# A change to a kernel

A Trainium2 kernel in Tile. Each change is traced through the code before it is run; then its result is given, and at the end why.

## The inputs

The reference program's inputs, by name, type and shape:

~~~text
x: float32 [3125, 256]
src: int32 [103125]
dst: int32 [103125]
L0_gnn_W_rel: float32 [256, 512]
L0_gnn_b_rel: float32 [512]
L0_gnn_W_root: float32 [256, 512]
L0_gnn_W_ih: float32 [2048, 512]
L0_gnn_W_hh: float32 [2048, 512]
L0_gnn_b_ih: float32 [2048]
L0_gnn_b_hh: float32 [2048]
L0_gnn_W_fc: float32 [512, 256]
L0_gnn_b_fc: float32 [256]
L0_mix_kln_weight: float32 [8, 1, 32]
L0_mix_kln_bias: float32 [8, 1, 32]
L0_mix_vln_weight: float32 [8, 1, 32]
L0_mix_vln_bias: float32 [8, 1, 32]
L0_ffn_Wr: float32 [256, 8]
L0_ffn_br: float32 [8]
L0_ffn_ln_g: float32 [8, 256]
L0_ffn_ln_b: float32 [8, 256]
L0_ffn_W1: float32 [8, 256, 1024]
L0_ffn_b1: float32 [8, 1024]
L0_ffn_W2: float32 [8, 1024, 256]
L0_ffn_b2: float32 [8, 256]
~~~

## The kernel

This version passes the check below.

~~~python
from contextlib import ExitStack
import concourse.bass as bass
import concourse.tile as tile
from concourse import mybir
from concourse.bass import ds
from concourse.masks import make_identity
from concourse._compat import with_exitstack
F32 = mybir.dt.float32
I32 = mybir.dt.int32
BF16 = mybir.dt.bfloat16
F32R = mybir.dt.float32r
AF = mybir.ActivationFunctionType
OP = mybir.AluOpType
AX = mybir.AxisListType
N = 3125
C = 256
P = 126
T = 25
LAST = N - (T - 1) * P
NP = T * P
TQ = 4
KC = C // 128
HEADS = 8
HC = C // HEADS
DH = 512
KH = DH // 128
NE = 8
HID = 1024
KF = HID // 128
LN_EPS = 1e-5
MIX_EPS = 1e-5
D = 6
NG = NP // D
GQ = 5
GP = NG // GQ
G = 8
GE = 256
GH = GE // 128
DT = D * T
BANK = 3
BATCH = 3
AC = 252
FAR = 1 << 20
MAGIC = 12582912.0
NONE = 3e38
@with_exitstack
def gps_layer(
    ctx: ExitStack,
    tc: tile.TileContext,
    n_edges: int,
    x, src, dst,
    W_rel, b_rel, W_root, W_ihT, b_ih, b_hh, W_fc, b_fc,
    kln_w, kln_b, vln_w, vln_b,
    Wr, br, ln_g, ln_b, W1, b1, W2, b2,
    out,
):
    nc = tc.nc
    NCP = src.shape[1]
    ROWS = -(-(NP + 128) // 128) * 128
    const = ctx.enter_context(tc.tile_pool(name="const", bufs=1))
    main = ctx.enter_context(tc.tile_pool(name="main", bufs=1))
    gw = ctx.enter_context(tc.tile_pool(name="gw", bufs=1))
    stat = ctx.enter_context(tc.tile_pool(name="stat", bufs=4))
    psum = ctx.enter_context(tc.tile_pool(name="psum", bufs=1, space=bass.MemoryType.PSUM))
    dram = ctx.enter_context(tc.tile_pool(name="dram", bufs=1, space=bass.MemoryType.DRAM))
    def ps_tr():
        return psum.tile([128, 512], F32, tag="tr", name="ps_tr", bufs=2)
    def ps_mm():
        return psum.tile([128, 512], F32, tag="mm", name="ps_mm", bufs=3)
    def ps_o():
        return psum.tile([128, 512], F32, tag="o", name="ps_o", bufs=3)
    def rows_of(vec, n, parts):
        return bass.AP(tensor=vec.tensor, offset=vec.offset, ap=[[0, parts], [1, n]])
    xn_dram = dram.tile([NP, C], F32, name="xn_dram")
    agg_dram = dram.tile([ROWS, C], F32, name="agg_dram")
    src_dram = dram.tile([NCP + GH, 128], F32, name="src_dram")
    dst_dram = dram.tile([NCP + GH, 128], F32, name="dst_dram")
    xT = main.tile([128, KC, NP], F32, name="xT")
    aggT = main.tile([128, KC, NP], F32, name="aggT")
    def tiles_of(ap, t0, t1):
        return ap[t0 * P:t1 * P, :].rearrange("(t p) c -> p t c", p=P)
    def load_nodes(to):
        nc.vector.memset(to[:, T - 1, :], 0.0)
        for t in range(0, T - 1, 6):
            nc.sync.dma_start(to[:, t:t + 6, :], tiles_of(x, t, t + 6))
        nc.sync.dma_start(to[:LAST, T - 1, :], x[(T - 1) * P:N, :])
    edges = ctx.enter_context(ExitStack())
    ep = edges.enter_context(tc.tile_pool(name="edges", bufs=1))
    rowT = ep.tile([128, NG, GH], BF16, name="rowT")
    keyT = ep.tile([128, NG, GH], BF16, name="keyT")
    hi = ep.tile([P, T, C], F32R, name="hi")
    lo = ep.tile([P, T, C], F32R, name="lo")
    normed = ExitStack()
    xn = normed.enter_context(tc.tile_pool(name="norm", bufs=1)).tile([P, T, C], F32, name="xn")
    found = ExitStack()
    sp = found.enter_context(tc.tile_pool(name="find", bufs=1))
    flat = ExitStack()
    qp = flat.enter_context(tc.tile_pool(name="flat", bufs=1))
    raw = qp.tile([128, 2, NCP], I32, name="raw")
    nc.scalar.dma_start(raw[:, 0, :], dst)
    nc.scalar.dma_start(raw[:, 1, :], src)
    behind = qp.tile([128, NCP], I32, name="behind")
    nc.vector.memset(behind[96:, :], FAR)
    nc.scalar.dma_start(behind[:127, :], dst[1:, :])
    nc.scalar.dma_start(behind[127:, :NCP - 1], dst[0:1, 1:])
    firsts = sp.tile([GP, NCP], I32, name="firsts")
    nc.scalar.dma_start(firsts, dst[0:1, :].to_broadcast([GP, NCP]))
    load_nodes(xn)
    ident = const.tile([128, 128], F32, name="ident")
    make_identity(nc, ident)
    cols = const.tile([128, 128], F32, name="cols")
    nc.gpsimd.iota(cols, pattern=[[1, 128]], base=0, channel_multiplier=0,
                   allow_small_or_imprecise_dtypes=True)
    part = const.tile([128, 1], F32, name="part")
    nc.gpsimd.iota(part, pattern=[[0, 1]], base=0, channel_multiplier=1,
                   allow_small_or_imprecise_dtypes=True)
    ones = const.tile([128, 128], F32, name="ones")
    nc.vector.memset(ones, 1.0)
    eps = const.tile([128, 1], F32, name="eps")
    nc.vector.memset(eps, LN_EPS)
    def layernorm(dst_ap, src_ap):
        st = stat.tile([P, 6], F32, name="bn")
        nc.vector.bn_stats(st, src_ap)
        mv = stat.tile([P, 2], F32, name="mv")
        nc.vector.bn_aggr(mv, st)
        sd = stat.tile([P, 1], F32, name="sd")
        nc.scalar.activation(sd, mv[:, 1:2], AF.Sqrt, bias=eps[:P])
        rs = stat.tile([P, 1], F32, name="rs")
        nc.vector.reciprocal(rs, sd)
        nc.vector.tensor_scalar(dst_ap, src_ap, mv[:, 0:1], rs, op0=OP.subtract, op1=OP.mult)
    def transposed(dst_ap, srcs):
        pt = ps_tr()
        for i, s in enumerate(srcs):
            nc.tensor.transpose(pt[:, i * P:(i + 1) * P], s, ident[:P, :P])
        nc.vector.tensor_copy(dst_ap, pt[:, :len(srcs) * P])
    kvbd = const.tile([128, KC, 128], F32, name="kvbd")
    total_i = const.tile([128, 1], I32, name="total_i")
    def find():
        for i, to in ((0, dst_dram), (1, src_dram)):
            ends = qp.tile([128, NCP], F32, name="ends", bufs=2)
            nc.vector.tensor_copy(ends, raw[:, i, :])
            rows = qp.tile([128, NCP // 128 + 1, 128], F32, name="rows", bufs=2)
            nr = -(-NCP // 128)
            for r in range(0, nr, 4):
                pt = ps_tr()
                m = min(4, nr - r)
                for j in range(m):
                    w = min(128, NCP - 128 * (r + j))
                    nc.tensor.transpose(pt[:w, 128 * j:128 * j + 128],
                                        ends[:, 128 * (r + j):128 * (r + j) + w], ident)
                w = min(128, NCP - 128 * (r + m - 1))
                if w == 128:
                    nc.scalar.copy(rows[:, r:r + m, :].rearrange("p r e -> p (r e)"),
                                   pt[:, :m * 128])
                else:
                    nc.scalar.copy(rows[:, r:r + m - 1, :].rearrange("p r e -> p (r e)"),
                                   pt[:, :(m - 1) * 128])
                    nc.scalar.copy(rows[:w, r + m - 1, :], pt[:w, (m - 1) * 128:m * 128])
            nf = NCP // 128
            nc.scalar.dma_start(to[:nf * 128, :].rearrange("(r p) e -> p r e", p=128),
                                rows[:, :nf, :])
            if NCP % 128:
                nc.scalar.dma_start(to[nf * 128:NCP, :], rows[:NCP % 128, nf, :])
            tail = qp.tile([GH, 128], F32, name=f"tail{i}")
            nc.vector.memset(tail, float(FAR) if i == 0 else 0.0)
            nc.scalar.dma_start(to[NCP:, :], tail)
        wrong = const.tile([128, 2], F32, name="wrong")
        order = qp.tile([128, NCP], F32, name="order")
        nc.vector.tensor_tensor(order, raw[:, 0, :], behind, OP.is_gt)
        nc.vector.tensor_reduce(wrong[:, 0:1], order, AX.X, OP.add)
        flat.close()
        gp = found.enter_context(tc.tile_pool(name="groups", bufs=1))
        limit = sp.tile([GP, GQ], F32, name="limit")
        nc.gpsimd.iota(limit, pattern=[[D * GP, GQ]], base=0, channel_multiplier=D,
                       allow_small_or_imprecise_dtypes=True)
        below = sp.tile([GP, GQ], F32, name="below")
        scr = sp.tile([GP, NCP], F32, name="scr")
        for q in range(GQ):
            nc.vector.tensor_scalar(scr, firsts, limit[:, q:q + 1], None, op0=OP.is_lt, op1=OP.add,
                                    accum_out=below[:, q:q + 1])
        at = sp.tile([GP, GQ], F32, name="at")
        nc.vector.tensor_scalar(at, below, -1.0, 0.0, op0=OP.add, op1=OP.max)
        at_i = sp.tile([GP, GQ], I32, name="at_i")
        nc.vector.tensor_copy(at_i, at)
        near = gp.tile([GP, GQ, 128], F32, name="near")
        for q in range(GQ):
            nc.gpsimd.indirect_dma_start(
                out=near[:, q, :], out_offset=None, in_=dst_dram[:, :],
                in_offset=bass.IndirectOffsetOnAxis(ap=at_i[:, q:q + 1], axis=0))
        yield
        for q in range(GQ):
            nc.vector.tensor_scalar(scr[:, :128], near[:, q, :], limit[:, q:q + 1], None,
                                    op0=OP.is_lt, op1=OP.add, accum_out=below[:, q:q + 1])
        begin_i = sp.tile([GP, GQ], I32, name="begin_i")
        nc.vector.scalar_tensor_tensor(begin_i, at, 128.0, below, op0=OP.mult, op1=OP.add)
        g_src = gp.tile([GP, GQ, GE], F32, name="g_src")
        key = gp.tile([GP, GQ, GE], F32, name="key")
        for q in range(GQ):
            for to, of in ((key, dst_dram), (g_src, src_dram)):
                nc.gpsimd.indirect_dma_start(
                    out=to[:, q, :], out_offset=None, in_=of.rearrange("n (e o) -> (n e) o", o=1),
                    in_offset=bass.IndirectOffsetOnAxis(ap=begin_i[:, q:q + 1], axis=0))
        yield
        st_ = gp.tile([GP, GQ, GE], F32, name="st_")
        full = gp.tile([128, GQ], F32, name="full")
        nc.vector.memset(full, 0.0)
        for q in range(GQ):
            nc.vector.tensor_scalar(key[:, q, :], key[:, q, :], limit[:, q:q + 1], None,
                                    op0=OP.subtract)
        nc.vector.tensor_scalar(full[:GP], key[:, :, GE - 1], D - 0.5, None, op0=OP.is_lt)
        nc.vector.tensor_scalar(st_, g_src, -(P - 1) / 2.0, 1.0 / P, op0=OP.add, op1=OP.mult)
        nc.vector.tensor_scalar(st_, st_, MAGIC, MAGIC, op0=OP.add, op1=OP.subtract)
        nc.vector.scalar_tensor_tensor(g_src, st_, -float(P), g_src, op0=OP.mult, op1=OP.add)
        nc.vector.scalar_tensor_tensor(key, key, float(T), st_, op0=OP.mult, op1=OP.add)
        nc.vector.tensor_reduce(wrong[:, 1:2], full, AX.X, OP.add)
        pw = ps_tr()
        nc.tensor.matmul(pw[:, :2], ones, wrong, start=True, stop=True)
        total_f = const.tile([128, 1], F32, name="total_f")
        nc.vector.tensor_reduce(total_f, pw[:, :2], AX.X, OP.add)
        nc.vector.tensor_copy(total_i, total_f)
        off = const.tile([128, 1], F32, name="off")
        nc.vector.tensor_scalar(off, total_f, 1.0, float(FAR), op0=OP.min, op1=OP.mult)
        nc.vector.tensor_scalar(key, key, off[:GP], None, op0=OP.add)
        for of, to in ((g_src, rowT), (key, keyT)):
            for q in range(GQ):
                pt = ps_tr()
                for h in range(GH):
                    nc.tensor.transpose(pt[:, h * GP:(h + 1) * GP], of[:, q, h * 128:h * 128 + 128],
                                        ident[:GP, :GP])
                nc.vector.tensor_copy(to[:, q * GP:(q + 1) * GP, :],
                                      pt[:, :GH * GP].rearrange("p (h g) -> p g h", h=GH))
        found.close()
    steps = find()
    next(steps)
    nc.gpsimd.memset(aggT, 0.0)
    for t in range(T):
        layernorm(xn[:, t, :], xn[:, t, :])
        nc.scalar.copy(hi[:, t, :], xn[:, t, :])
        nc.vector.tensor_tensor(lo[:, t, :], xn[:, t, :], hi[:, t, :], OP.subtract)
        if t == 10:
            next(steps)
        if t % 5 == 4:
            nc.sync.dma_start(tiles_of(xn_dram, t - 4, t + 1), xn[:, t - 4:t + 1, :])
        if t % TQ == TQ - 1 or t == T - 1:
            t0 = t - t % TQ
            for k in range(KC):
                transposed(xT[:, k, t0 * P:(t + 1) * P],
                           [xn[:, u, 128 * k:128 * k + 128] for u in range(t0, t + 1)])
    for _ in steps:
        pass
    with normed:
        with tc.tile_pool(name="mix", bufs=2) as mp:
            TB = 5
            pkv = [ps_o() for _ in range(KC)]
            for b in range(T // TB):
                s = slice(TB * b, TB * b + TB)
                q = xn[:, s, :].rearrange("p t (h c) -> p (t h) c", c=HC)
                nh = TB * HEADS
                mean = stat.tile([P, nh], F32, name="hmean", bufs=2)
                nc.vector.tensor_reduce(mean, q, AX.X, OP.add)
                nc.vector.tensor_scalar(mean, mean, 1.0 / HC, None, op0=OP.mult)
                d = mp.tile([P, nh, HC], F32, name="d")
                nc.vector.tensor_tensor(d, q, mean[:, :, None].to_broadcast([P, nh, HC]),
                                        OP.subtract)
                sq = mp.tile([P, nh, HC], F32, name="sq", bufs=1)
                nc.scalar.activation(sq, d, AF.Square)
                std = stat.tile([P, nh], F32, name="hstd", bufs=2)
                nc.vector.tensor_reduce(std, sq, AX.X, OP.add)
                nc.scalar.activation(std, std, AF.Sqrt, scale=1.0 / (HC - 1))
                nc.vector.tensor_scalar(std, std, MIX_EPS, None, op0=OP.add)
                nc.vector.reciprocal(std, std)
                dn = mp.tile([P, TB, KC, 132], F32, name="dn")
                nc.gpsimd.memset(dn[:, :, :, 128:], 1.0)
                for h in range(KC):
                    nc.vector.tensor_tensor(
                        dn[:, :, h, :128].rearrange("p t (h c) -> p t h c", c=HC),
                        d.rearrange("p (t k h) c -> p t k h c", t=TB, k=KC)[:, :, h],
                        std.rearrange("p (t k h) -> p t k h", t=TB, k=KC)[:, :, h, :, None]
                        .to_broadcast([P, TB, HEADS // KC, HC]), OP.mult)
                for i in range(TB):
                    t = TB * b + i
                    n = P if t < T - 1 else LAST
                    for h in range(KC):
                        nc.tensor.matmul(pkv[h][:, :132], dn[:n, i, h, :128], dn[:n, i, h, :],
                                         start=(t == 0), stop=(t == T - 1))
            wcol = mp.tile([128, 2, KC], F32, name="wcol", bufs=1)
            for i, ap in enumerate((kln_w, kln_b)):
                nc.sync.dma_start(wcol[:, i, :], ap.rearrange("(k p) -> p k", p=128))
            wrow = mp.tile([128, 2, KC, 128], F32, name="wrow", bufs=1)
            for i, ap in enumerate((vln_w, vln_b)):
                nc.sync.dma_start(wrow[:, i].rearrange("p k c -> p (k c)"), rows_of(ap, C, 128))
            heads = mp.tile([128, 128], F32, name="heads", bufs=1)
            nc.vector.memset(heads, 0.0)
            for i in range(128 // HC):
                nc.vector.memset(heads[i * HC:(i + 1) * HC, i * HC:(i + 1) * HC], 1.0 / N)
            for h in range(KC):
                S = mp.tile([128, 132], F32, name="S")
                nc.vector.tensor_copy(S, pkv[h][:, :132])
                kw, kb = wcol[:, 0, h:h + 1], wcol[:, 1, h:h + 1]
                vw, vb = wrow[:, 0, h, :], wrow[:, 1, h, :]
                pt = ps_tr()
                nc.tensor.transpose(pt[:, :128], S[:, 128:129].to_broadcast([128, 128]), ident)
                kn = mp.tile([128, 128], F32, name="kn")
                nc.vector.tensor_scalar(kn, S[:, :128], kw, None, op0=OP.mult)
                nc.vector.scalar_tensor_tensor(kn, pt[:, :128], kb, kn, op0=OP.mult, op1=OP.add)
                k1 = mp.tile([128, 1], F32, name="k1")
                nc.vector.tensor_scalar(k1, kb, float(N), None, op0=OP.mult)
                nc.vector.scalar_tensor_tensor(k1, S[:, 128:129], kw, k1, op0=OP.mult, op1=OP.add)
                nc.vector.tensor_tensor(kn, kn, vw, OP.mult)
                nc.vector.scalar_tensor_tensor(kn, vb, k1, kn, op0=OP.mult, op1=OP.add)
                nc.vector.tensor_tensor(kn, kn, heads, OP.mult)
                nc.vector.tensor_tensor(kvbd[:, h, :], kn, ident, OP.add)
    total = nc.values_load(total_i[0:1, 0:1], min_val=0, max_val=128 * NCP + NG)
    with tc.If(total > 0):
        with tc.tile_pool(name="any", bufs=1) as ap_:
            zero = ap_.tile([128, C], F32, name="zero")
            nc.vector.memset(zero, 0.0)
            for i in range(ROWS // 128):
                nc.sync.dma_start(agg_dram[128 * i:128 * i + 128, :], zero)
            before = ap_.tile([128, 128], F32, name="before")
            nc.vector.tensor_scalar(before, cols, part, None, op0=OP.is_lt)
            spare = ap_.tile([128, 1], F32, name="spare")
            nc.vector.tensor_scalar(spare, part, float(NP), None, op0=OP.add)
            with tc.For_i(0, NCP, 1) as g:
                ge = ap_.tile([128, 2], I32, name="ge")
                nc.sync.dma_start(ge[:, 0:1], src[:, ds(g, 1)])
                nc.sync.dma_start(ge[:, 1:2], dst[:, ds(g, 1)])
                gd = ap_.tile([128, 1], F32, name="gd")
                nc.vector.tensor_copy(gd, ge[:, 1:2])
                real = ap_.tile([128, 1], F32, name="real")
                nc.vector.tensor_scalar(real, gd, float(N), None, op0=OP.is_lt)
                xg = ap_.tile([128, C], F32, name="xg")
                nc.gpsimd.indirect_dma_start(
                    out=xg, out_offset=None, in_=xn_dram[:, :],
                    in_offset=bass.IndirectOffsetOnAxis(ap=ge[:, 0:1], axis=0))
                pt = ps_tr()
                nc.tensor.transpose(pt[:, :128], gd.to_broadcast([128, 128]), ident)
                same = ap_.tile([128, 128], F32, name="same")
                nc.vector.tensor_scalar(same, pt[:, :128], gd, None, op0=OP.is_equal)
                po = ps_o()
                nc.tensor.matmul(po[:, :C], same, xg, start=True, stop=True)
                sums = ap_.tile([128, C], F32, name="sums")
                nc.scalar.copy(sums, po[:, :C])
                scr2 = ap_.tile([128, 128], F32, name="scr2")
                rank = ap_.tile([128, 1], F32, name="rank")
                nc.vector.scalar_tensor_tensor(scr2, same, 1.0, before, op0=OP.mult,
                                               op1=OP.mult, accum_out=rank)
                first = ap_.tile([128, 1], F32, name="first")
                nc.vector.scalar_tensor_tensor(first, rank, 0.0, real, op0=OP.is_equal, op1=OP.mult)
                to = ap_.tile([128, 1], F32, name="to")
                nc.vector.tensor_tensor(to, gd, spare, OP.subtract)
                nc.vector.tensor_tensor(to, to, first, OP.mult)
                to_i = ap_.tile([128, 1], I32, name="to_i")
                nc.vector.tensor_tensor(to_i, to, spare, OP.add)
                nc.gpsimd.indirect_dma_start(
                    out=agg_dram[:, :], out_offset=bass.IndirectOffsetOnAxis(ap=to_i, axis=0),
                    in_=sums, in_offset=None, compute_op=OP.add)
            for t0 in range(0, T, TQ):
                ts = range(t0, min(T, t0 + TQ))
                ag = ap_.tile([P, TQ, C], F32, name="ag")
                nc.sync.dma_start(ag[:, :len(ts), :], tiles_of(agg_dram, t0, t0 + len(ts)))
                for k in range(KC):
                    transposed(aggT[:, k, t0 * P:(t0 + len(ts)) * P],
                               [ag[:, i, 128 * k:128 * k + 128] for i in range(len(ts))])
    with tc.tile_pool(name="adj", bufs=2) as jp:
        two_f = jp.tile([128, DT, GH], F32, name="two_f", bufs=1)
        nc.gpsimd.iota(two_f, pattern=[[1, DT], [0, GH]], base=0, channel_multiplier=0,
                       allow_small_or_imprecise_dtypes=True)
        two = jp.tile([128, 1, DT, GH], BF16, name="two", bufs=1)
        nc.vector.tensor_copy(two[:, 0], two_f)
        def build(A, g0, n):
            hr = jp.tile([128, BATCH, P, GH], BF16, name="hr")
            hk = jp.tile([128, BATCH, DT, GH], BF16, name="hk")
            for to, of, w in ((hr, rowT, P), (hk, keyT, DT)):
                nc.vector.tensor_tensor(
                    to[:, :n], two[:, :, :w, :].to_broadcast([128, n, w, GH]),
                    of[:, g0:g0 + n, None, :].to_broadcast([128, n, w, GH]), OP.is_equal)
            for b in range(0, n, BANK):
                m = min(BANK, n - b)
                pa = ps_mm()
                for i in range(m):
                    for h in range(GH):
                        nc.tensor.matmul(pa[:P, i * DT:(i + 1) * DT], hr[:, b + i, :, h],
                                         hk[:, b + i, :, h], start=(h == 0), stop=(h == GH - 1))
                c0 = (g0 + b) * D % AC
                nc.scalar.copy(A[:, :, c0:c0 + m * D],
                               pa[:P, :m * DT].rearrange("p (d t) -> p t d", t=T))
                yield
        def whole(c):
            A = jp.tile([P, T, AC], F32R, name="A")
            g0, g1 = c * AC // D, min(NG, (c + 1) * AC // D)
            def parts():
                for g in range(g0, g1, BATCH):
                    yield from build(A, g, min(BATCH, g1 - g))
            return A, parts()
        nchunk = -(-NP // AC)
        A, parts = whole(0)
        for _ in parts:
            pass
        for c in range(nchunk):
            n = min(AC, NP - c * AC)
            nxt, parts = whole(c + 1) if c + 1 < nchunk else (None, iter(()))
            pg = [ps_o() for _ in range(KC)]
            for t in range(T):
                for k in range(KC):
                    for of in (hi, lo):
                        nc.tensor.matmul(pg[k][:, :n], of[:, t, 128 * k:128 * k + 128],
                                         A[:, t, :n], start=(t == 0 and of is hi),
                                         stop=(t == T - 1 and of is lo))
                if t % 2:
                    next(parts, None)
            for _ in parts:
                pass
            for k in range(KC):
                col = aggT[:, k, c * AC:c * AC + n]
                nc.vector.tensor_tensor(col, pg[k][:, :n], col, OP.add)
            A = nxt
    edges.close()
    late = ctx.enter_context(tc.tile_pool(name="late", bufs=1))
    base = late.tile([P, T, C], F32, name="base")
    load_nodes(base)
    bfc = late.tile([P, 1, C], F32, name="bfc")
    nc.sync.dma_start(bfc[:, 0, :], rows_of(b_fc, C, P))
    wrel = gw.tile([128, KC, DH], F32, name="wrel")
    wroot = gw.tile([128, KC, DH], F32, name="wroot")
    wih = gw.tile([128, KH, 3, DH], F32, name="wih")
    wfc = gw.tile([128, KH, C], F32, name="wfc")
    brel = gw.tile([128, KH], F32, name="brel")
    bg = gw.tile([128, 4, KH], F32, name="bg")
    bg2 = gw.tile([128, 4, KH], F32, name="bg2")
    nc.sync.dma_start(wrel, W_rel.rearrange("(k p) m -> p k m", p=128))
    nc.sync.dma_start(wroot, W_root.rearrange("(k p) m -> p k m", p=128))
    wv = W_ihT.rearrange("(k p) m -> p k m", p=128)
    for i, gate in enumerate((0, 2, 3)):
        nc.sync.dma_start(wih[:, :, i, :], wv[:, :, gate * DH:(gate + 1) * DH])
    nc.sync.dma_start(wfc, W_fc.rearrange("(k p) m -> p k m", p=128))
    nc.sync.dma_start(brel, b_rel)
    nc.sync.dma_start(bg.rearrange("p g k -> p (g k)"), b_ih)
    nc.sync.dma_start(bg2.rearrange("p g k -> p (g k)"), b_hh)
    nc.vector.tensor_tensor(bg, bg, bg2, OP.add)
    wr = gw.tile([128, KC, NE], F32, name="wr")
    nc.sync.dma_start(wr, Wr.rearrange("(k p) e -> p k e", p=128))
    brb = gw.tile([P, 1, NE], F32, name="brb")
    nc.sync.dma_start(brb[:, 0, :], rows_of(br, NE, P))
    lng = gw.tile([128, NE, KC], F32, name="lng")
    lnb = gw.tile([128, NE, KC], F32, name="lnb")
    b1s = gw.tile([128, NE, KF], F32, name="b1s")
    b2s = gw.tile([NE, C], F32, name="b2s")
    nc.sync.dma_start(lng.rearrange("p e k -> p (e k)"), ln_g)
    nc.sync.dma_start(lnb.rearrange("p e k -> p (e k)"), ln_b)
    nc.sync.dma_start(b1s.rearrange("p e k -> p (e k)"), b1)
    nc.sync.dma_start(b2s, b2)
    ew = ctx.enter_context(tc.tile_pool(name="ew", bufs=2))
    def expert_weights(e):
        w1 = ew.tile([128, KC, HID], F32, name="w1")
        w2 = ew.tile([128, KF, C], F32, name="w2")
        nc.sync.dma_start(w1, W1[e].rearrange("(k p) m -> p k m", p=128))
        nc.sync.dma_start(w2, W2[e].rearrange("(k p) m -> p k m", p=128))
        return w1, w2
    experts = {0: expert_weights(0)}
    gates = const.tile([P, T, NE], F32, name="gates")
    with tc.tile_pool(name="gnn", bufs=1) as hp, tc.tile_pool(name="rt", bufs=2) as rp:
        CT = TQ * P
        def chunk(t0):
            ts = range(t0, min(T, t0 + TQ))
            nt = len(ts)
            n = nt * P
            tok = slice(t0 * P, t0 * P + n)
            nc.gpsimd.tensor_tensor(base[:, t0:t0 + nt, :], base[:, t0:t0 + nt, :],
                                    bfc.to_broadcast([P, nt, C]), OP.add)
            hT = hp.tile([128, KH, CT], F32, name="hT")
            for m in range(KH):
                ms = slice(128 * m, 128 * m + 128)
                pm = ps_mm()
                for k in range(KC):
                    nc.tensor.matmul(pm[:, :n], wroot[:, k, ms], xT[:, k, tok],
                                     start=(k == 0), stop=False)
                for k in range(KC):
                    nc.tensor.matmul(pm[:, :n], wrel[:, k, ms], aggT[:, k, tok],
                                     start=False, stop=(k == KC - 1))
                nc.scalar.activation(hT[:, m, :n], pm[:, :n], AF.Relu, bias=brel[:, m:m + 1])
            hl = hp.tile([128, KH, CT], F32, name="hl")
            for m in range(KH):
                act = hp.tile([128, 3, CT], F32, name="act", bufs=2)
                for i, gate in enumerate((0, 2, 3)):
                    pm = ps_mm()
                    for k in range(KH):
                        nc.tensor.matmul(pm[:, :n], wih[:, k, i, 128 * m:128 * m + 128],
                                         hT[:, k, :n], start=(k == 0), stop=(k == KH - 1))
                    nc.scalar.activation(act[:, i, :n], pm[:, :n],
                                         AF.Tanh if gate == 2 else AF.Sigmoid,
                                         bias=bg[:, gate, m:m + 1])
                nc.vector.tensor_tensor(act[:, 0, :n], act[:, 0, :n], act[:, 1, :n], OP.mult)
                nc.scalar.activation(act[:, 1, :n], act[:, 0, :n], AF.Tanh)
                nc.vector.tensor_tensor(hl[:, m, :n], act[:, 2, :n], act[:, 1, :n], OP.mult)
            xl = rp.tile([P, TQ, C], F32, name="xl")
            x2 = rp.tile([P, TQ, C], F32, name="x2")
            for i, t in enumerate(ts):
                po = ps_o()[:P, :C]
                for k in range(KH):
                    nc.tensor.matmul(po, hl[:, k, i * P:(i + 1) * P], wfc[:, k, :],
                                     start=(k == 0), stop=False)
                for k in range(KC):
                    nc.tensor.matmul(po[:, 128 * k:128 * k + 128], xT[:, k, t * P:(t + 1) * P],
                                     kvbd[:, k, :], start=False, stop=(k == KC - 1))
                nc.vector.tensor_tensor(base[:, t, :], po, base[:, t, :], OP.add)
                layernorm(xl[:, i, :], base[:, t, :])
                layernorm(x2[:, i, :], xl[:, i, :])
            lT = rp.tile([128, KC, CT], F32, name="lT", bufs=1)
            for k in range(KC):
                ks = slice(128 * k, 128 * k + 128)
                transposed(lT[:, k, :n], [xl[:, i, ks] for i in range(nt)])
                transposed(xT[:, k, tok], [x2[:, i, ks] for i in range(nt)])
            pr = ps_tr()
            for i in range(nt):
                for k in range(KC):
                    nc.tensor.matmul(pr[:P, i * NE:(i + 1) * NE], lT[:, k, i * P:(i + 1) * P],
                                     wr[:, k, :], start=(k == 0), stop=(k == KC - 1))
            shape = [P, nt, NE]
            def wide(name):
                return rp.tile([P, TQ, NE], F32, name=name)[:, :nt, :]
            def row(name):
                return rp.tile([P, TQ], F32, name=name)[:, :nt]
            def over(r):
                return r[:, :, None].to_broadcast(shape)
            lg = wide("lg")
            nc.vector.tensor_tensor(lg, pr[:P, :nt * NE].rearrange("p (t e) -> p t e", e=NE),
                                    brb.to_broadcast(shape), OP.add)
            top = row("top")
            nc.vector.tensor_reduce(top, lg, AX.X, OP.max)
            pb = wide("pb")
            nc.vector.tensor_tensor(pb, lg, over(top), OP.subtract)
            nc.scalar.activation(pb, pb, AF.Exp)
            den = row("den")
            nc.vector.tensor_reduce(den, pb, AX.X, OP.add)
            nc.vector.reciprocal(den, den)
            nc.vector.tensor_tensor(pb, pb, over(den), OP.mult)
            chosen = wide("chosen")
            left = lg
            for r in range(2):
                if r:
                    left = wide("left")
                    nc.vector.scalar_tensor_tensor(left, chosen, -NONE, lg, op0=OP.mult, op1=OP.add)
                    top = row("top2")
                    nc.vector.tensor_reduce(top, left, AX.X, OP.max)
                pos = wide(f"pos{r}")
                nc.vector.tensor_tensor(pos, left, over(top), OP.is_lt)
                nc.vector.scalar_tensor_tensor(
                    pos, pos, float(NE),
                    cols[:P, None, :NE].to_broadcast(shape), op0=OP.mult, op1=OP.add)
                low = row(f"low{r}")
                nc.vector.tensor_reduce(low, pos, AX.X, OP.min)
                hit = chosen if r == 0 else wide("hit")
                nc.vector.tensor_tensor(hit, cols[:P, None, :NE].to_broadcast(shape), over(low),
                                        OP.is_equal)
                if r:
                    nc.vector.tensor_tensor(chosen, chosen, hit, OP.add)
            nc.vector.tensor_tensor(pb, pb, chosen, OP.mult)
            two = row("two")
            nc.vector.tensor_reduce(two, pb, AX.X, OP.add)
            nc.vector.reciprocal(two, two)
            gt = gates[:, t0:t0 + nt, :]
            nc.vector.tensor_tensor(gt, pb, over(two), OP.mult)
            pg = ps_tr()
            for i, t in enumerate(ts):
                nc.tensor.transpose(pg[:NE, i * P:(i + 1) * P], gates[:, t, :], ident[:P, :P])
            gT = rp.tile([NE, CT], F32, name="gT")
            nc.vector.tensor_copy(gT[:, :n], pg[:NE, :n])
            for i, t in enumerate(ts):
                po = ps_o()[:P, :C]
                nc.tensor.matmul(po, gT[:, i * P:(i + 1) * P], b2s, start=True, stop=True)
                nc.vector.tensor_tensor(base[:, t, :], po, base[:, t, :], OP.add)
        for t0 in range(0, T, TQ):
            chunk(t0)
    with tc.tile_pool(name="ffn", bufs=2) as fp:
        for e in range(NE):
            w1, w2 = experts[e]
            if e + 1 < NE:
                experts[e + 1] = expert_weights(e + 1)
            for t0 in range(0, T, TQ):
                ts = range(t0, min(T, t0 + TQ))
                n = len(ts) * P
                xe = fp.tile([128, KC, TQ * P], F32, name="xe")
                for k in range(KC):
                    nc.vector.tensor_scalar(xe[:, k, :n], xT[:, k, t0 * P:t0 * P + n],
                                            lng[:, e, k:k + 1], lnb[:, e, k:k + 1],
                                            op0=OP.mult, op1=OP.add)
                hf = fp.tile([128, KF, TQ * P], F32, name="hf")
                for m in range(KF):
                    pm = ps_mm()
                    for k in range(KC):
                        nc.tensor.matmul(pm[:, :n], w1[:, k, 128 * m:128 * m + 128], xe[:, k, :n],
                                         start=(k == 0), stop=(k == KC - 1))
                    nc.scalar.activation(hf[:, m, :n], pm[:, :n], AF.Gelu, bias=b1s[:, e, m:m + 1])
                for i, t in enumerate(ts):
                    po = ps_o()[:P, :C]
                    for m in range(KF):
                        nc.tensor.matmul(po, hf[:, m, i * P:(i + 1) * P], w2[:, m, :],
                                         start=(m == 0), stop=(m == KF - 1))
                    nc.vector.scalar_tensor_tensor(base[:, t, :], po, gates[:, t, e:e + 1],
                                                   base[:, t, :], op0=OP.mult, op1=OP.add)
                if e == NE - 1:
                    for t in ts:
                        r = P if t < T - 1 else LAST
                        nc.sync.dma_start(out[t * P:t * P + r, :], base[:r, t, :])
def kernel(**inputs):
    import numpy as _np
    import concourse.bacc as _bacc
    import concourse.tile as _tile
    from concourse import mybir as _mybir
    from concourse.bass_utils import run_bass_kernel_spmd as _run
    a = {k: _np.asarray(v) for k, v in inputs.items()}
    n_edges = a["src"].shape[0]
    n_pad = -n_edges % (128 * G)
    def edges(v, fill):
        return _np.concatenate([v, _np.full(n_pad, fill, v.dtype)]).reshape(-1, 128).T
    def columns(v):
        return v.reshape(-1, 128).T
    ordered = {
        "x": a["x"],
        "src": edges(a["src"], 0),
        "dst": edges(a["dst"], FAR),
        "W_rel": a["L0_gnn_W_rel"],
        "b_rel": columns(a["L0_gnn_b_rel"]),
        "W_root": a["L0_gnn_W_root"],
        "W_ihT": a["L0_gnn_W_ih"].T,
        "b_ih": columns(a["L0_gnn_b_ih"]),
        "b_hh": columns(a["L0_gnn_b_hh"]),
        "W_fc": a["L0_gnn_W_fc"],
        "b_fc": a["L0_gnn_b_fc"],
        "kln_w": a["L0_mix_kln_weight"].reshape(-1),
        "kln_b": a["L0_mix_kln_bias"].reshape(-1),
        "vln_w": a["L0_mix_vln_weight"].reshape(-1),
        "vln_b": a["L0_mix_vln_bias"].reshape(-1),
        "Wr": a["L0_ffn_Wr"],
        "br": a["L0_ffn_br"],
        "ln_g": columns(a["L0_ffn_ln_g"]),
        "ln_b": columns(a["L0_ffn_ln_b"]),
        "W1": a["L0_ffn_W1"],
        "b1": columns(a["L0_ffn_b1"]),
        "W2": a["L0_ffn_W2"],
        "b2": a["L0_ffn_b2"],
    }
    nc = _bacc.Bacc("TRN2", target_bir_lowering=False, num_devices=1)
    arrays, args = {}, []
    for name, v in ordered.items():
        v = _np.ascontiguousarray(v)
        arrays[f"in_{name}_dram"] = v
        args.append(nc.dram_tensor(f"in_{name}_dram", v.shape, _mybir.dt.from_np(v.dtype),
                                   kind="ExternalInput").ap())
    args.append(nc.dram_tensor("out_0_dram", a["x"].shape, F32, kind="ExternalOutput").ap())
    with _tile.TileContext(nc) as tc:
        gps_layer(tc, n_edges, *args)
    r = _run(nc, [arrays], core_ids=[0])
    return r.results[0]["out_0_dram"]
~~~

## The check

Each version is built for the chip and then run in the instruction-level simulator with its race detector on. The run must end, and the outputs must be finite and agree with the reference within bounds. A version can fail by a data race, a semaphore race, a deadlock, NaN or inf, wrong values, a read of memory that it has not written, or a refusal by the build. The simulator fills memory that was never written with NaN and refuses most reads of bytes that still belong to an earlier tile. Tile gives a tile its slot at its first write; tiles of one tag take their slots in the order in which the code first writes them, while other ready work may be reordered; a deadlock over slots is found when the kernel is built. The race detector takes semaphore waits and drains, with what follows from them, as order. Queue order serves between TensorE's matmuls and transposes, except in the row-tile case below; on another engine it does not order a compute instruction's write after an earlier compute instruction's read, whatever the distance. It also counts as data races, when nothing orders them, two engines on one PSUM bank and 32-partition quadrant, reads included; two matmuls from different row tiles of one tiling mode into one bank and quadrant; and two Pool instructions in which different Q7 cores both read or both write the same 16 partitions, the cores being counted from each operand's start partition. A wait on an engine's compute instruction covers its earlier compute instructions. Most reads of SBUF or PSUM bytes last written under another tensor's name are refused, padding included.

## Change 1, to the kernel above

~~~diff
--- before.py
+++ after.py
@@ -33,6 +33,13 @@
 NG = NP // D
 GQ = 5
 GP = NG // GQ
+SB = 256
+NX = N // SB + 1
+NBLK = 2 * N // SB + NE
+R = -(-N // SB) * SB
+ROW = C + NE + 1
+XROWS = NE * R + SB
+KS = 2 * KC + KF
 G = 8
 GE = 256
 GH = GE // 128
@@ -73,6 +80,8 @@
         return bass.AP(tensor=vec.tensor, offset=vec.offset, ap=[[0, parts], [1, n]])
     xn_dram = dram.tile([NP, C], F32, name="xn_dram")
     agg_dram = dram.tile([ROWS, C], F32, name="agg_dram")
+    xs_dram = dram.tile([XROWS, ROW], F32, name="xs_dram")
+    acc_dram = dram.tile([N + 128, C], F32, name="acc_dram")
     src_dram = dram.tile([NCP + GH, 128], F32, name="src_dram")
     dst_dram = dram.tile([NCP + GH, 128], F32, name="dst_dram")
     xT = main.tile([128, KC, NP], F32, name="xT")
@@ -248,6 +257,14 @@
                            [xn[:, u, 128 * k:128 * k + 128] for u in range(t0, t + 1)])
     for _ in steps:
         pass
+    blank = ep.tile([128, ROW], F32, name="blank")
+    nc.gpsimd.memset(blank, 0.0)
+    nc.gpsimd.iota(blank[:, C + NE:].bitcast(I32), pattern=[[0, 1]], base=N, channel_multiplier=1)
+    xs_b = xs_dram.rearrange("(n p) c -> p n c", p=128)
+    nb = XROWS // 128
+    for i in range(0, nb, 42):
+        w = min(42, nb - i)
+        nc.sync.dma_start(xs_b[:, i:i + w, :], blank[:, None, :].to_broadcast([128, w, ROW]))
     with normed:
         with tc.tile_pool(name="mix", bufs=2) as mp:
             TB = 5
@@ -442,23 +459,30 @@
     nc.sync.dma_start(wr, Wr.rearrange("(k p) e -> p k e", p=128))
     brb = gw.tile([P, 1, NE], F32, name="brb")
     nc.sync.dma_start(brb[:, 0, :], rows_of(br, NE, P))
-    lng = gw.tile([128, NE, KC], F32, name="lng")
-    lnb = gw.tile([128, NE, KC], F32, name="lnb")
-    b1s = gw.tile([128, NE, KF], F32, name="b1s")
     b2s = gw.tile([NE, C], F32, name="b2s")
-    nc.sync.dma_start(lng.rearrange("p e k -> p (e k)"), ln_g)
-    nc.sync.dma_start(lnb.rearrange("p e k -> p (e k)"), ln_b)
-    nc.sync.dma_start(b1s.rearrange("p e k -> p (e k)"), b1)
     nc.sync.dma_start(b2s, b2)
-    ew = ctx.enter_context(tc.tile_pool(name="ew", bufs=2))
-    def expert_weights(e):
-        w1 = ew.tile([128, KC, HID], F32, name="w1")
-        w2 = ew.tile([128, KF, C], F32, name="w2")
-        nc.sync.dma_start(w1, W1[e].rearrange("(k p) m -> p k m", p=128))
-        nc.sync.dma_start(w2, W2[e].rearrange("(k p) m -> p k m", p=128))
-        return w1, w2
-    experts = {0: expert_weights(0)}
+    keep = ctx.enter_context(tc.tile_pool(name="keep", bufs=1))
+    tri = keep.tile([P, P], BF16, name="tri")
+    nc.vector.tensor_scalar(tri, cols[:P, :P], part[:P], None, op0=OP.is_gt)
+    onesb = keep.tile([P, 128], BF16, name="onesb")
+    nc.vector.memset(onesb, 1.0)
+    first = keep.tile([128, 1, NE], F32, name="first")
+    nc.vector.tensor_scalar(first[:, 0, :], cols[:, :NE], float(R), None, op0=OP.mult)
+    token = keep.tile([P, T], I32, name="token")
+    nc.gpsimd.iota(token, pattern=[[P, T]], base=0, channel_multiplier=1)
+    valid = keep.tile([P, 1], F32, name="valid")
+    nc.vector.tensor_scalar(valid, part[:P], float(LAST), None, op0=OP.is_lt)
+    seen = keep.tile([P, NE], BF16, name="seen")
+    nc.vector.memset(seen, 0.0)
     gates = const.tile([P, T, NE], F32, name="gates")
+    small = keep.tile([128, KS, NE], F32, name="small")
+    with tc.tile_pool(name="cols", bufs=1) as cp:
+        o = 0
+        for ap, k in ((ln_g, KC), (ln_b, KC), (b1, KF)):
+            of = cp.tile([128, NE, k], F32, name=f"of{o}")
+            nc.sync.dma_start(of.rearrange("p e k -> p (e k)"), ap)
+            nc.vector.tensor_copy(small[:, o:o + k, :], of.rearrange("p e k -> p k e"))
+            o += k
     with tc.tile_pool(name="gnn", bufs=1) as hp, tc.tile_pool(name="rt", bufs=2) as rp:
         CT = TQ * P
         def chunk(t0):
@@ -494,7 +518,7 @@
                 nc.scalar.activation(act[:, 1, :n], act[:, 0, :n], AF.Tanh)
                 nc.vector.tensor_tensor(hl[:, m, :n], act[:, 2, :n], act[:, 1, :n], OP.mult)
             xl = rp.tile([P, TQ, C], F32, name="xl")
-            x2 = rp.tile([P, TQ, C], F32, name="x2")
+            rows = rp.tile([P, TQ, ROW], F32, name="rows")
             for i, t in enumerate(ts):
                 po = ps_o()[:P, :C]
                 for k in range(KH):
@@ -505,12 +529,11 @@
                                      kvbd[:, k, :], start=False, stop=(k == KC - 1))
                 nc.vector.tensor_tensor(base[:, t, :], po, base[:, t, :], OP.add)
                 layernorm(xl[:, i, :], base[:, t, :])
-                layernorm(x2[:, i, :], xl[:, i, :])
+                layernorm(rows[:, i, :C], xl[:, i, :])
             lT = rp.tile([128, KC, CT], F32, name="lT", bufs=1)
             for k in range(KC):
                 ks = slice(128 * k, 128 * k + 128)
                 transposed(lT[:, k, :n], [xl[:, i, ks] for i in range(nt)])
-                transposed(xT[:, k, tok], [x2[:, i, ks] for i in range(nt)])
             pr = ps_tr()
             for i in range(nt):
                 for k in range(KC):
@@ -535,12 +558,12 @@
             nc.vector.tensor_reduce(den, pb, AX.X, OP.add)
             nc.vector.reciprocal(den, den)
             nc.vector.tensor_tensor(pb, pb, over(den), OP.mult)
-            chosen = wide("chosen")
+            hits = [wide("hit0"), wide("hit1")]
             left = lg
             for r in range(2):
                 if r:
                     left = wide("left")
-                    nc.vector.scalar_tensor_tensor(left, chosen, -NONE, lg, op0=OP.mult, op1=OP.add)
+                    nc.vector.scalar_tensor_tensor(left, hits[0], -NONE, lg, op0=OP.mult, op1=OP.add)
                     top = row("top2")
                     nc.vector.tensor_reduce(top, left, AX.X, OP.max)
                 pos = wide(f"pos{r}")
@@ -550,17 +573,47 @@
                     cols[:P, None, :NE].to_broadcast(shape), op0=OP.mult, op1=OP.add)
                 low = row(f"low{r}")
                 nc.vector.tensor_reduce(low, pos, AX.X, OP.min)
-                hit = chosen if r == 0 else wide("hit")
-                nc.vector.tensor_tensor(hit, cols[:P, None, :NE].to_broadcast(shape), over(low),
+                nc.vector.tensor_tensor(hits[r], cols[:P, None, :NE].to_broadcast(shape), over(low),
                                         OP.is_equal)
-                if r:
-                    nc.vector.tensor_tensor(chosen, chosen, hit, OP.add)
+            chosen = rp.tile([P, TQ, NE], BF16, name="chosen")[:, :nt, :]
+            nc.vector.tensor_tensor(chosen, hits[0], hits[1], OP.add)
+            if ts[-1] == T - 1:
+                nc.vector.tensor_scalar(chosen[:, nt - 1, :], chosen[:, nt - 1, :], valid, None,
+                                        op0=OP.mult)
             nc.vector.tensor_tensor(pb, pb, chosen, OP.mult)
             two = row("two")
             nc.vector.tensor_reduce(two, pb, AX.X, OP.add)
             nc.vector.reciprocal(two, two)
             gt = gates[:, t0:t0 + nt, :]
             nc.vector.tensor_tensor(gt, pb, over(two), OP.mult)
+            prior = rp.tile([P, TQ, NE], BF16, name="prior")
+            for i in range(nt):
+                nc.vector.tensor_copy(prior[:, i, :], seen)
+                nc.vector.tensor_tensor(seen, seen, chosen[:, i, :], OP.add)
+            pp = ps_tr()[:P, :nt * NE]
+            nc.tensor.matmul(pp, tri, chosen.rearrange("p t e -> p (t e)"), start=True, stop=False)
+            nc.tensor.matmul(pp, onesb[:, :P], prior[:, :nt, :].rearrange("p t e -> p (t e)"),
+                             start=False, stop=True)
+            slot = wide("slot")
+            nc.vector.tensor_tensor(slot, pp.rearrange("p (t e) -> p t e", e=NE),
+                                    first[:P].to_broadcast(shape), OP.add)
+            nc.vector.tensor_copy(rows[:, :nt, C:C + NE], gt)
+            nc.vector.tensor_copy(rows[:, :nt, C + NE:].bitcast(I32), token[:, t0:t0 + nt, None])
+            for r in range(2):
+                mine = wide(f"mine{r}")
+                nc.vector.tensor_tensor(mine, slot, hits[r], OP.mult)
+                at = rp.tile([P, TQ], F32, name=f"at{r}")
+                nc.vector.tensor_reduce(at[:, :nt], mine, AX.X, OP.add)
+                at_i = rp.tile([P, TQ], I32, name=f"at_i{r}")
+                nc.vector.tensor_copy(at_i[:, :nt], at[:, :nt])
+                for i, t in enumerate(ts):
+                    w = P if t < T - 1 else LAST
+                    put = nc.gpsimd.indirect_dma_start(
+                        out=xs_dram[:, :],
+                        out_offset=bass.IndirectOffsetOnAxis(ap=at_i[:w, i:i + 1], axis=0),
+                        in_=rows[:w, i, :], in_offset=None)
+                    tc.declare_no_dep(put.ins, group="puts", reason="rows of their own")
+                    tc.add_to_no_dep_group("puts", put.ins)
             pg = ps_tr()
             for i, t in enumerate(ts):
                 nc.tensor.transpose(pg[:NE, i * P:(i + 1) * P], gates[:, t, :], ident[:P, :P])
@@ -570,39 +623,113 @@
                 po = ps_o()[:P, :C]
                 nc.tensor.matmul(po, gT[:, i * P:(i + 1) * P], b2s, start=True, stop=True)
                 nc.vector.tensor_tensor(base[:, t, :], po, base[:, t, :], OP.add)
+            nc.sync.dma_start(acc_dram[t0 * P:(t0 + nt) * P, :].rearrange("(t p) c -> p t c", p=P),
+                              base[:, t0:t0 + nt, :])
         for t0 in range(0, T, TQ):
             chunk(t0)
-    with tc.tile_pool(name="ffn", bufs=2) as fp:
+    ND = NBLK - NE
+    with tc.tile_pool(name="plan", bufs=1) as lp:
+        steps = lp.tile([128, 1, NX - 1], F32, name="steps")
+        nc.vector.tensor_scalar(steps[:, 0, :], cols[:, :NX - 1], 1.0, float(SB),
+                                op0=OP.add, op1=OP.mult)
+        upto = lp.tile([128, NE, NE], F32, name="upto")
         for e in range(NE):
-            w1, w2 = experts[e]
-            if e + 1 < NE:
-                experts[e + 1] = expert_weights(e + 1)
-            for t0 in range(0, T, TQ):
-                ts = range(t0, min(T, t0 + TQ))
-                n = len(ts) * P
-                xe = fp.tile([128, KC, TQ * P], F32, name="xe")
+            nc.vector.tensor_scalar(upto[:, e, :], cols[:, :NE], float(e), None, op0=OP.is_le)
+        pc = ps_tr()[:, :NE]
+        nc.tensor.matmul(pc, onesb, seen, start=True, stop=True)
+        held = lp.tile([128, NE], F32, name="held")
+        nc.vector.tensor_copy(held, pc)
+        full = lp.tile([128, NE, NX - 1], F32, name="full")
+        nc.vector.tensor_tensor(full, held[:, :, None].to_broadcast([128, NE, NX - 1]),
+                                steps.to_broadcast([128, NE, NX - 1]), OP.is_gt)
+        more = lp.tile([128, 1, NE], F32, name="more")
+        nc.vector.tensor_reduce(more[:, 0, :], full, AX.X, OP.add)
+        nc.vector.tensor_tensor(upto, upto, more.to_broadcast([128, NE, NE]), OP.mult)
+        ends = lp.tile([128, 1, NE], F32, name="ends")
+        nc.vector.tensor_reduce(ends[:, 0, :], upto, AX.X, OP.add)
+        past = lp.tile([128, ND, NE], F32, name="past")
+        nc.vector.tensor_tensor(past, cols[:, :ND, None].to_broadcast([128, ND, NE]),
+                                ends.to_broadcast([128, ND, NE]), OP.is_ge)
+        who = lp.tile([128, ND, 1], F32, name="who")
+        nc.vector.tensor_reduce(who[:, :, 0], past, AX.X, OP.add)
+        nc.vector.tensor_tensor(past, past, more.to_broadcast([128, ND, NE]), OP.mult)
+        gone = lp.tile([128, ND], F32, name="gone")
+        nc.vector.tensor_reduce(gone, past, AX.X, OP.add)
+        nc.vector.tensor_tensor(gone, cols[:, :ND], gone, OP.subtract)
+        nc.vector.tensor_scalar(gone, gone, 1.0, float(SB), op0=OP.add, op1=OP.mult)
+        nc.vector.scalar_tensor_tensor(gone, who[:, :, 0], float(R), gone, op0=OP.mult, op1=OP.add)
+        nc.vector.tensor_scalar(gone, gone, float(NE * R), None, op0=OP.min)
+        begin_i = keep.tile([128, ND], I32, name="begin_i")
+        nc.vector.tensor_copy(begin_i, gone)
+        is_who = keep.tile([128, ND, NE], F32, name="is_who")
+        nc.vector.tensor_tensor(is_who, who.to_broadcast([128, ND, NE]),
+                                cols[:, None, :NE].to_broadcast([128, ND, NE]), OP.is_equal)
+        nc.vector.tensor_scalar(gone, who[:, :, 0], float(NE - 1), None, op0=OP.min)
+        who_i = keep.tile([128, ND], I32, name="who_i")
+        nc.vector.tensor_copy(who_i, gone)
+    SP = (mybir.EngineType.SP,)
+    NH = SB // 128
+    with tc.tile_pool(name="ffn", bufs=2) as fp, tc.tile_pool(name="ew", bufs=3) as ew:
+        for b in range(NBLK):
+            if b < NE:
+                begin, e = b * R, b
+                xs_b, w1_b, w2_b = xs_dram[begin:begin + SB, :], W1[e], W2[e]
+            else:
+                j = b - NE
+                begin = nc.values_load(begin_i[0:1, j:j + 1], engines=SP, min_val=0, max_val=NE * R)
+                e = nc.values_load(who_i[0:1, j:j + 1], engines=SP, min_val=0, max_val=NE - 1)
+                xs_b = xs_dram[ds(begin, SB), :]
+                w1_b, w2_b = (w[ds(e, 1), :, :].rearrange("o r m -> (o r) m") for w in (W1, W2))
+            w1 = ew.tile([128, KC, HID], F32, name="w1")
+            w2 = ew.tile([128, KF, C], F32, name="w2")
+            nc.sync.dma_start(w1, w1_b.rearrange("(k p) m -> p k m", p=128))
+            nc.sync.dma_start(w2, w2_b.rearrange("(k p) m -> p k m", p=128))
+            if b < NE:
+                sm = small[:, :, b]
+            else:
+                all_ = fp.tile([128, KS, NE], F32, name="all_")
+                nc.vector.tensor_tensor(all_, small,
+                                        is_who[:, j:j + 1, :].to_broadcast([128, KS, NE]), OP.mult)
+                sm = fp.tile([128, KS], F32, name="sm")
+                nc.vector.tensor_reduce(sm, all_, AX.X, OP.add)
+            lng, lnb, b1s = sm[:, :KC], sm[:, KC:2 * KC], sm[:, 2 * KC:]
+            xs = fp.tile([128, NH, ROW], F32, name="xs", bufs=3)
+            nc.sync.dma_start(xs, xs_b.rearrange("(h p) c -> p h c", p=128))
+            pt = ps_tr()
+            for k in range(KC):
+                for h in range(NH):
+                    nc.tensor.transpose(pt[:, k * SB + h * 128:k * SB + h * 128 + 128],
+                                        xs[:, h, 128 * k:128 * k + 128], ident)
+            xe = fp.tile([128, KC, SB], F32, name="xe")
+            for k in range(KC):
+                nc.vector.tensor_scalar(xe[:, k, :], pt[:, k * SB:(k + 1) * SB],
+                                        lng[:, k:k + 1], lnb[:, k:k + 1], op0=OP.mult, op1=OP.add)
+            hf = fp.tile([128, KF, SB], F32, name="hf")
+            for m in range(KF):
+                pm = ps_mm()[:, :SB]
                 for k in range(KC):
-                    nc.vector.tensor_scalar(xe[:, k, :n], xT[:, k, t0 * P:t0 * P + n],
-                                            lng[:, e, k:k + 1], lnb[:, e, k:k + 1],
-                                            op0=OP.mult, op1=OP.add)
-                hf = fp.tile([128, KF, TQ * P], F32, name="hf")
+                    nc.tensor.matmul(pm, w1[:, k, 128 * m:128 * m + 128], xe[:, k, :],
+                                     start=(k == 0), stop=(k == KC - 1))
+                nc.scalar.activation(hf[:, m, :], pm, AF.Gelu, bias=b1s[:, m:m + 1])
+            for h in range(NH):
+                if b < NE:
+                    gate = xs[:, h, C + e:C + e + 1]
+                else:
+                    gate = fp.tile([128, 1], F32, name="gate", bufs=4)
+                    scr = fp.tile([128, NE], F32, name="scr", bufs=4)
+                    nc.vector.scalar_tensor_tensor(scr, xs[:, h, C:C + NE], 1.0, is_who[:, j, :],
+                                                   op0=OP.mult, op1=OP.mult, accum_out=gate)
+                po = ps_o()[:, :C]
                 for m in range(KF):
-                    pm = ps_mm()
-                    for k in range(KC):
-                        nc.tensor.matmul(pm[:, :n], w1[:, k, 128 * m:128 * m + 128], xe[:, k, :n],
-                                         start=(k == 0), stop=(k == KC - 1))
-                    nc.scalar.activation(hf[:, m, :n], pm[:, :n], AF.Gelu, bias=b1s[:, e, m:m + 1])
-                for i, t in enumerate(ts):
-                    po = ps_o()[:P, :C]
-                    for m in range(KF):
-                        nc.tensor.matmul(po, hf[:, m, i * P:(i + 1) * P], w2[:, m, :],
-                                         start=(m == 0), stop=(m == KF - 1))
-                    nc.vector.scalar_tensor_tensor(base[:, t, :], po, gates[:, t, e:e + 1],
-                                                   base[:, t, :], op0=OP.mult, op1=OP.add)
-                if e == NE - 1:
-                    for t in ts:
-                        r = P if t < T - 1 else LAST
-                        nc.sync.dma_start(out[t * P:t * P + r, :], base[:r, t, :])
+                    nc.tensor.matmul(po, hf[:, m, 128 * h:128 * h + 128], w2[:, m, :],
+                                     start=(m == 0), stop=(m == KF - 1))
+                y = fp.tile([128, C], F32, name="y", bufs=4)
+                nc.vector.tensor_scalar(y, po, gate, None, op0=OP.mult)
+                nc.gpsimd.indirect_dma_start(
+                    out=acc_dram[:, :],
+                    out_offset=bass.IndirectOffsetOnAxis(ap=xs[:, h, C + NE:].bitcast(I32), axis=0),
+                    in_=y, in_offset=None, compute_op=OP.add)
+    nc.sync.dma_start(out, acc_dram[:N, :])
 def kernel(**inputs):
     import numpy as _np
     import concourse.bacc as _bacc
~~~

### Trace

1. The hunks, in order.
- Constants: SB=256, NX=13, NBLK=24+8=32, R=13·256=3328, ROW=265, XROWS=26624+256=26880, KS=12.
- New DRAM tiles `xs_dram` [26880,265] and `acc_dram` [3253,256].
- `blank` in `ep`: Pool memset and iota, then five broadcast DMAs into `xs_dram`.
- `lng`, `lnb`, `b1s` and the early `ew` pool go. Pool `keep` arrives with `tri`, `onesb`, `first`, `token`, `valid`, `seen`, `small`.
- `x2` becomes `rows` [126,4,265]; the transpose of `x2` into `xT` goes.
- `hits`, a bf16 `chosen` masked by `valid`, rank matmuls into tag "tr", scatters in group "puts".
- Each chunk stores `base` to `acc_dram`.
- Pool `plan`, the 32-block expert loop with accumulating scatters, and a final DMA to `out`.

2. Fill of `xs_dram`. nb=210, and i=0,42,…,168 with w=42 covers every row. The memset and the iota on `blank` cover the same 128 partitions from partition 0, and Tile orders them through the tile. Blank rows hold features 0, gates 0 and token N+p, that is 3125..3252, inside `acc_dram`'s 3253 rows. As float bits these tokens are denormals and finite.

3. Do the puts lose their order against the fill or the later reads? `tc.declare_no_dep(put.ins, group="puts", ...)` names only members of the group, and the fill DMAs are never added to it. The bodies of these two calls are not printed, so nothing further is claimed. The puts need disjoint rows: `tri[p,c]=c>p` counts earlier partitions of the same tile, and `prior` counts earlier tiles. The slot e·3328+rank has rank below 3125, so slots are unique. `start=True` stands only on the first matmul into `pp`.

4. The mask. Only the chunk t0=24 (nt=1) meets `ts[-1] == T - 1`. There `valid` = part<101, and
`nc.vector.tensor_scalar(chosen[:, nt - 1, :], chosen[:, nt - 1, :], valid, None, op0=OP.mult)`
sets `chosen` to 0 on partitions 101..125. In the passing version those padding rows kept two chosen experts and a positive sum.

5. What reads the masked rows next?
- `nc.vector.tensor_tensor(pb, pb, chosen, OP.mult)` gives pb=0 in all eight columns of partitions 101..125.
- `tensor_reduce(two, pb, AX.X, OP.add)` gives two=0.
- `nc.vector.reciprocal(two, two)` gives inf.
- `tensor_tensor(gt, pb, over(two), OP.mult)` gives 0·inf = NaN in `gates[101:126, 24, :]`.

No line adds an epsilon or restricts these operations to `LAST` partitions. Inf and NaN arise in the last chunk on every schedule and for any input.

6. How far does the NaN go?
- `rows[:, :nt, C:C + NE]` receives it, but the puts send `rows[:w, i, :]` with w=101, so `xs_dram` stays clean.
- `nc.tensor.transpose(pg[:NE, ...], gates[:, t, :], ident[:P, :P])` reads all 126 partitions, the NaN rows included. The Trainium skill, "TensorE: Matmul & The Clock Gate", describes a transpose as a matmul of the data against the identity, contracting over partitions. Under that arithmetic NaN·0 contaminates every column of `gT`, the 101 real tokens too. If the transpose only moves data, columns 101..125 alone are NaN; the Trainium skill does not say which holds for NaN.
- `matmul(po, gT[:, ...], b2s)` takes the NaN operand, and `base[:, 24, :]` gains NaN at least on partitions 101..125.
- The new store writes all 126 partitions to `acc_dram[3024:3150]`, so rows 3125..3149 are NaN, and under the arithmetic reading rows 3024..3124 as well, which `out` copies.

7. Who writes `acc_dram` before the accumulating scatters read it? The chunk stores cover rows 0..3149 (t0=0: 0..503; t0=20: 2520..3023; t0=24: 3024..3149). A blank row at partition p adds into row 3125+p. For p≥25 that is 3150..3252, which no line writes. Block b=0 holds blank rows only if expert 0 has under 256 tokens, but the unused blocks, with `begin` clamped to NE·R, are wholly blank, and partial last blocks end in blanks. The read side of `compute_op=OP.add` therefore meets unwritten rows. In the passing code `agg_dram` was zeroed over its spare rows. This would come after step 5, and these rows lie outside `acc_dram[:N, :]`.

8. The plan. `held` is the count per expert, summing to 6250. `steps` = 256..3072, `more` = number of extra blocks, at most 24 = ND in total. With held=781 each: more=3, ends=3,6,…,24. For j=0: who=0, begin=256. For j=4: who=1, gone=4−3=1, begin=3328+512. For j=23: who=7, begin=7·3328+768. For j past the last end, who=8 and begin clamps to 26624, whose 256 rows end at 26880. In those blocks `is_who` is 0, so `sm` and `gate` are 0. `seen` counts at most 25 per partition, exact in bf16.

9. The expert loop.
- `pt` takes four 128-column transposes, 512 columns, one bank.
- `po` and `pm` groups each open with `start=True`.
- Indices within one scatter are unique: real tokens once per expert, blank tokens 3125+p once per partition.
- Successive scatters are ordered through `acc_dram`, with no dependency removed.
- Each VectorE instruction has at most one PSUM tensor input, and no new Pool instruction touches PSUM.
- The SP register budget for 48 `values_load` calls cannot be formed from the printed lines.

10. SBUF per partition.
- Edge phase: `blank` adds 1060 B. During `adj`: `gw` about 43 KB (smaller than before), `main` 50400, `ep` 54600+1060, `adj` about 50400+1200+600+3024+3600, `const` about 4 KB: about 212 KB. That is near the limit of about 208 KiB, so in bytes: `gw` 4096+4096+24576+4096+1024 plus about 250 = 38140, correcting the 43 KB. With `stat` under 2 KB the total is about 205000 B, which fits.
- Expert phase: `main` 50400, `gw` 38140, `late` 26624, `ew` 3·16384=49152, `ffn` about 6360+4096+16384+4096+1100=32000, `keep`, `const` and `stat` about 8000: about 204400 B, which fits.

11. Weighing. The reciprocal of zero in chunk t0=24 is certain, independent of schedule and data, and it precedes the expert loop: inf in `two`, NaN in `gates`, carried through the transpose and the `b2s` matmul into `base` and `acc_dram`. The read of unwritten `acc_dram` rows 3150..3252 ranks second, being later. A race around the puts or a build refusal over registers is possible but not shown by the printed lines. The forecast is a failure by non-finite values, first met in the last chunk.

Verdict before the run: it produces NaN or inf (chance of passing: 17 in 100).

### Result

The version produced NaN or inf.

~~~text
NonfiniteError: two_6875 has 200 nonfinite elements, 19.841269841269842%
~~~

## Trying a fix

Step 5 found it: `two` is zero on 25 partitions; read through `over(two)`, 25·8 gives the message's 200 of 126·8 = 1008. Masking must follow the gates, before `seen` counts. Step 7's rows 3150..3252 need zeros too.

~~~diff
--- before.py
+++ after.py
@@ -266,4 +266,5 @@
         w = min(42, nb - i)
         nc.sync.dma_start(xs_b[:, i:i + w, :], blank[:, None, :].to_broadcast([128, w, ROW]))
+    nc.sync.dma_start(acc_dram[NP:, :], blank[:N + 128 - NP, :C])
     with normed:
         with tc.tile_pool(name="mix", bufs=2) as mp:
@@ -578,7 +579,4 @@
             chosen = rp.tile([P, TQ, NE], BF16, name="chosen")[:, :nt, :]
             nc.vector.tensor_tensor(chosen, hits[0], hits[1], OP.add)
-            if ts[-1] == T - 1:
-                nc.vector.tensor_scalar(chosen[:, nt - 1, :], chosen[:, nt - 1, :], valid, None,
-                                        op0=OP.mult)
             nc.vector.tensor_tensor(pb, pb, chosen, OP.mult)
             two = row("two")
@@ -587,4 +585,7 @@
             gt = gates[:, t0:t0 + nt, :]
             nc.vector.tensor_tensor(gt, pb, over(two), OP.mult)
+            if ts[-1] == T - 1:
+                nc.vector.tensor_scalar(chosen[:, nt - 1, :], chosen[:, nt - 1, :], valid, None,
+                                        op0=OP.mult)
             prior = rp.tile([P, TQ, NE], BF16, name="prior")
             for i in range(nt):
~~~

Padding tokens again have two chosen experts and a positive sum, so `two` and `gates` stay finite, while `seen` and the ranks still count only real tokens. The added DMA zeroes the 103 rows 3150..3252 from zero columns of `blank` and takes no SBUF. The build got past space and registers. What remains is the unrun expert loop: ordering around group "puts", the loads at register offsets and the accumulating scatters. Chance of passing: 77 in 100.

The patched version passed the check.

The run confirms that keeping the mask off the gates removes the non-finite values, and no second fault showed; the patched version was not run on a chip. The patch cures the fault, adds no order around the gates and gives up nothing of the change. The text before the patch says that rows 3150..3252 "need zeros too": `out` takes `acc_dram[:N, :]`, which excludes them, so the need is not proven.

## Why change 1 failed

A mask meant for counting must not reach a sum that is then inverted, unless the padding rows are left out there too or the sum is kept away from zero on them. The rule is arithmetic. The kernel was protected because `chosen` kept its two experts on padding rows.

On a chip the same zero would reach the reciprocal. The puts and `out` leave padding rows out, so real tokens are harmed only if NaN spreads through the transpose of `gates[:, t, :]`.

The trace in hindsight. Step 5 decided it, following the masked rows from step 4 to the reciprocal. Step 10 miscounts the edge phase: `ep` holds 2·25600 + 2·2100 = 55400 B before `blank`, not 54600, and the step's figures then sum to about 209800 B, not 205000; that is still under the limit of about 212,800 B. Steps 7 and 11 count the accumulating scatters into unwritten `acc_dram` rows as a second way to fail. No run shows that: the first stopped earlier, and the patched version zeroes rows 3150..3252. Its pass does settle, for the check only, the doubts over the "puts" group, the 48 `values_load` calls and SBUF space. The doubt of step 6, whether NaN spreads through the transpose, stays open, since the first run stopped before it and the patched version has no NaN there.

To carry over. When a change adds a mask that zeroes padding rows, follow the masked tile to every later sum that feeds a `reciprocal` over all partitions, and check whether that sum becomes 0 on the masked rows.
